# A change to a kernel

A Trainium2 kernel in raw Bass. Each change is traced through the code before it is run; then its result is given, and at the end why.

## The inputs

From the reference program:

~~~python
kernel_name = 'mk_xattn_ffn_d1_seqx_r8_828e6c'
~~~

The reference program's inputs, by name, type and shape:

~~~text
x: float32 [64, 128, 128]
ctx_768: float32 [64, 77, 96]
L0_xattn_q_w: float32 [128, 128]
L0_xattn_q_b: float32 [128]
L0_xattn_kv_w: float32 [96, 256]
L0_xattn_kv_b: float32 [256]
L0_xattn_proj_w: float32 [128, 128]
L0_xattn_proj_b: float32 [128]
L0_ffn_gamma: float32 [128]
L0_ffn_beta: float32 [128]
L0_ffn_router_w: float32 [8, 128]
L0_ffn_W1: float32 [8, 128, 512]
L0_ffn_W2: float32 [8, 512, 128]
~~~

## The kernel

This version passes the check below. Parts that the changes do not touch are left out, as marked.

~~~python
from contextlib import ExitStack
import concourse.bass as bass
from concourse import mybir
F = mybir.dt.float32
R = mybir.dt.float32r
U32 = mybir.dt.uint32
ALU = mybir.AluOpType
ACT = mybir.ActivationFunctionType
AX = mybir.AxisListType
NB, S, D = 64, 128, 128
CS, CD = 77, 96
H, HD = 16, 8
E, FF = 8, 512
BLK = 512
NBLK = (2 * NB * S + E * (BLK - 1)) // BLK
AREA = NB * S + BLK
K1 = 18
NYO = 8
ROW = 144
NC = NB // 4
TC = 4 * S
KC = 4 * CS
SCALE = float(HD) ** -0.5
# ... lines 24 to 30 stand in the diff
    def __getitem__(self, name):
        if name not in self.made:
            self.made[name] = self.ctx.enter_context(self.nc.semaphore("s_" + name))
        return self.made[name]
class Waiter:
    def __init__(self, eng, sems):
        self.eng, self.sems, self.met = eng, sems, {}
    def wait_ge(self, name, value):
        if value > self.met.get(name, 0):
            self.met[name] = value
            self.eng.wait_ge(self.sems[name], value)
def stage_order():
    at = lambda c, *names: [(n, c) for n in names] if 0 <= c < NC else []
    gap = lambda n: [None] * n
    def front(c0, i):
        c, n = c0 + 1, c0 + 2
        if i == 0:
            return at(c, "CT", "CH", "CL", "XT", "XP")
        if i == 1:
            return at(c, "KP", "QP", "KH") + at(n, "LX") + at(c, "KL", "QH", "QL") + [None]
        if i == 2:
            two = [("KG", c, 0), ("KG", c, 1), ("KG", c, 2), ("KG", c, 3), ("QG", c, 0), ("QG", c, 1)]
            return (two if 0 <= c < NC else []) + at(n, "A0", "A1", "A2") + (at(n, "WP") if n == 0 else [])
        two = [("QG", c, 2), ("QG", c, 3)]
# ... lines 55 to 64 stand in the diff
            out += [("SW", c, j)] + gap(5 if c < NC - 4 else 2)
        return out
    def table(k):
        return ([("TA", k, j) for j in range(13)] + gap(8) + [("TM", k), ("TE", k)] + [("TA", k, j) for j in range(13, 18) if k == 1])
    def counted(c):
        i = COUNTED.index(c)
        return ([("PD",)] if c == NC - 1 else []) + [("TN", i, j) for j in range(3)] + {NC - 4: table(1), NC - 1: table(2)}.get(c, [])
# ... lines 72 to 74 left out
    def put(step):
        if step:
            out.append(step)
            if step[:1] == ("TP",) and step[2] == 16:
                if blocks:
                    scatters.extend(("SW", step[1], j) for j in range(8))
                else:
                    tails[2] += gap(3) + rows(step[1])
            if step[:1] == ("TP",) and step[2] == 13 and step[1] in COUNTED:
# ... lines 84 to 88 left out
    for t in range(-8, NB + 4):
        c0, i = divmod(t, 4)
        if i == 1 and 0 <= c0 - 2 < NC:
            tails[0] += norms(c0 - 2)
        if i == 1 and 0 <= c0 - 3 < NC:
            tails[1] += router(c0 - 3)
        if t >= 4 and t % 6 == 4 and t // 6 < E:
            put(("WL", t // 6))
        if t >= 5 and t % 6 in (5, 0) and (t - 5) // 6 < E:
            put(("WS", (t - 5) // 6, 0 if t % 6 == 5 else 1))
        near = front(c0, i)
        steps = []
        if t % 2 == 1 and ok(t + 1):
            put(("KD", (t + 1) // 2))
# ... lines 103 to 109 stand in the diff
                steps.append((name, b, int(s[2:])) if s[2:] else (name, b))
        n = max(len(steps), 1)
        fed = 0
        for k in range(n):
            if k < len(steps):
# ... lines 115 to 121 left out
    tails[1] += gap(max(len(tails[0]) - len(tails[1]), 0) + 3) + router(NC - 2)
    tails[0] += norms(NC - 1)
    tails[1] += gap(max(len(tails[0]) - len(tails[1]), 0) + 5) + router(NC - 1)
# ... lines 125 to 128 left out
    for step in expert_steps():
        put(step)
        if step[0] in ("M1", "M2"):
# ... lines 132 to 135 left out
        if step[0] == "M1":
            late = step[1] >= (10 if step[2] == 3 else NBLK - 3)
# ... lines 138 to 142 left out
        if step[0] == "YT" and step[1] == NBLK - 1:
# ... lines 144 to 147 left out
BANKED = ("XT", "QP", "CT", "KP", "QG", "KG", "VP", "MT", "OT", "ON", "PR", "ZT", "RT", "LT", "RK", "TM")
def bank_uses(order):
# ... lines 150 to 153 left out
            k = 2 if late else n % 3
            uses[step] = (k, taken[k])
            taken[k] += 1
            n += 1
# ... lines 158 to 163 stand in the diff
    rest = list(range(NC))
    loaded = 0
    for k in range(4 * NBLK + LAG + 4):
        u, f = divmod(k, 4)
        if u < NBLK:
            out.append(("M1", u, f))
            if f == 3 and u + 3 < NBLK:
                out.append(("BW1", u + 3))
        if f == (3 if u < NBLK - 6 else 0) and 0 <= u - 2 < NBLK:
            out.append(("YT", u - 2))
        if f == 1 and u + 1 < NBLK:
            out.append(("BT", u + 1))
        k2 = k - LAG
        if 0 <= k2 < 4 * NBLK:
            u2, f2 = divmod(k2, 4)
            out.append(("M2", u2, f2))
            if f2 == 3:
                out.append(("YC", u2))
                if u2 + 3 < NBLK:
                    out.append(("BW2", u2 + 3))
        if f == 1 and u >= 2 and rest:
            out.append(("RL", rest.pop(0)))
        if f == 2 and u + 3 < NBLK:
            out.append(("BX", u + 3))
        if f == 0 and FIRST_SUM <= u < NBLK:
# ... lines 189 to 192 left out
            out.append(("YL", loaded))
            loaded += 1
    for c in range(loaded, NC + 2):
        if c < NC:
            out.append(("YL", c))
# ... lines 198 to 201 left out
def xattn_moe(nc, x, ctx_in, qw, qb, kw, kb, vw, vb, pw, pb, gam, bet, rwT, W1, W2, ident, sel, one24, iota, cst, tok, spare, out):
    st = ExitStack()
    with st:
        sems = Sems(nc, st)
# ... lines 206 to 208 left out
        xs = nc.dram_tensor("xs", (E * AREA + (E - 1) * BLK, ROW), F, kind="Internal").ap()
# ... lines 210 to 213 left out
        tri = tile(st, "tri", [128, 128])
        ones = tile(st, "ones", [128, 128])
        tri16 = tile(st, "tri16", [128, 16, 16])
        places = tile(st, "places", [128, 9])
        p512, eoff = places[:, 0:1], places[:, 1:9]
        eo2 = tile(st, "eo2", [128, 33])
        tokf = tile(st, "tokf", [128, 4], F, 2)
        dst = tile(st, "dst", [128, 4, 8])
        ws = tile(st, "ws", [128, 4, 512], R)
        idf = tile(st, "idf", [128, 128])
        selr = tile(st, "selr", [128, 16, 128], R)
        rwh, rwl = tile(st, "rw", [128, 128], R, 2)
        cols = tile(st, "cols", [128, 8])
        iot = tile(st, "iot", [128, 4, 8])
# ... lines 228 to 250 left out
        tsum = tile(st, "tsum", [128, 8], F, 2)
# ... lines 252 to 293 left out
        qd = tile(sa, "qd", [128, 2, 4, 4, S], R, 2)
        kd = tile(sa, "kd", [128, 2, 4, 4, CS], R, 2)
# ... lines 296 to 307 left out
        tris = tri16, tile(sb, "tri32", [128, 32, 32])
        cum = cum1, tris[1]
        xnb = tile(sb, "xnb", [128, TC], F, 2)
        gh, gl = tile(sb, "gh", [128, TC], R, 2), tile(sb, "gl", [128, TC], R, 2)
        sf = tile(sb, "sf", [128, TC], F, 3)
        sh = tile(sb, "sh", [128, TC], R, 6)
        sl = tile(sb, "sl", [128, TC], R, 6)
        w1 = [ws[:, 0:2, :]] + [t[:, :, :] for t in tile(sb, "w1o", [128, 2, 512], R, 2)]
        w2 = [ws[:, 2:4, :]] + [t[:, :, :] for t in tile(sb, "w2o", [128, 2, 512], R, 2)]
        yT = tile(sb, "yT", [128, TC], F, 2)
        yo = tile(sb, "yo", [128, 4, 128], F, NYO)
        w8 = tile(sb, "w8", [128, 4, 2, 8], F)
        w4 = tile(sb, "w4", [128, 4, 2], F, NYO + 4)
        to = tile(sb, "to", [128, 4], U32, NYO + 4)
        rr = tile(sb, "rr", [128, NC, TC])
        y0, y1 = tile(sb, "y0", [128, TC], F, 4), tile(sb, "y1", [128, TC], F, 4)
        sb.close()
        pt = lambda name, n: [st.enter_context(nc.psum_tensor(f"{name}{i}", [128, 512], F)) for i in range(n)]
        pm, ps, pT, po = pt("pm", 3), pt("ps", 2), pt("pt", 2), pt("po", 1)[0]
        order = stage_order()
        scored, layered, n, m = {}, {}, 0, 0
        for step in order:
            n += step[0] == "SC"
            m += step[0] == "M1"
            scored[step], layered[step] = n, m
        uses, taken_a = bank_uses(order)
# ... lines 334 to 339 stand in the diff
        rows_res = res.rearrange("b n d -> (b n) d")
        def bank(*step):
            s, n = uses[step]
            return pm[s], f"pm{s}", n
        def freed(*step):
            s, n = uses[step]
            return f"pm{s}", n + 1
        qc_done = lambda c, g: freed("QG", c, g)
        kc_done = lambda c, g: freed("KG", c, g)
        block = st.enter_context(nc.Block())
        @block.sync
        def _(eng):
            w = Waiter(eng, sems)
            def load(dst, src, name):
                eng.dma_start(dst, src).then_inc(sems[name], 16)
            def x_load(c):
                load(xin[c % 4][:, :, :], x[4 * c:4 * c + 4].rearrange("b n d -> n b d"), f"lx{c % 4}")
            def c_load(c):
                load(cin[c % 3][:, :, :], ctx_in[4 * c:4 * c + 4].rearrange("b m d -> m b d"), f"lc{c % 3}")
# ... lines 359 to 382 stand in the diff
                    load(kd[s][32 * j:32 * j + 24, :, :, j, :].rearrange("p i g m -> p (i g) m").bitcast(F),
                         kc[c % 2][32 * j:32 * j + 24, i:i + 2, :, :].rearrange("p i g m -> p (i g) m").bitcast(F), f"kd{s}")
            def QD(p):
# ... lines 386 to 392 stand in the diff
                    load(qd[s][32 * j:32 * j + 24, :, :, j, :].rearrange("p i g m -> p (i g) m").bitcast(F),
                         qc[c % 2][32 * j:32 * j + 24, i:i + 2, :, :].rearrange("p i g m -> p (i g) m").bitcast(F), f"qd{s}")
            def XS(c):
                w.wait_ge("xr", 4 * c + 4)
                load(res[4 * c:4 * c + 4].rearrange("b n d -> n b d"), xr[c % 2][:, :, :], f"sx{c % 2}")
            def WL(e_):
                s = e_ % 2
                w.wait_ge("wlo", 2 * (e_ - 1))
                load(wr[s][:, 0, :], W1[e_], f"wr{s}")
                load(wr[s][:, 1, :].rearrange("p (k d) -> p k d", k=4), W2v[e_], f"wr{s}")
            def WS(e_, k):
                if k:
                    w.wait_ge("wlo", 2 * e_ + 2)
                    load(wsd[e_].rearrange("a p w -> p a w"), ws[:, :, :].bitcast(F), "wst")
            def many(src, lo, hi, top):
                return list(nc.values_load_multi_w_load_instructions(src[0:1, lo:hi], engines=[mybir.EngineType.SP], min_val=0,
                                                                     max_val=top)[1])
            def PD():
                w.wait_ge("padi", 1)
                for at in many(padi, 0, E, E * AREA - BLK):
                    load(xs[bass.ds(at, BLK), :].rearrange("(p q) w -> p (q w)", p=128),
                         spare[0:BLK, :].rearrange("(p q) w -> p (q w)", p=128), "pads")
            at_row, at_exp = {}, {}
            def BX(u):
                if u not in at_row:
                    w.wait_ge("tab", 1 if u < K1 else 2)
                    top = min(u + 4, K1 if u < K1 else NBLK)
                    at_row.update(zip(range(u, top), many(offi, u, top, E * AREA + (E - 2) * BLK)))
                    at_exp.update(zip(range(u, top), many(ebi, u, top, E - 1)))
                    for s in range(2):
                        w.wait_ge(f"sw{s}", 128 * ((NC - 2 - s) // 2 if u < K1 else NC // 2))
                    if u >= K1:
                        w.wait_ge("pads", 16 * (E + 1))
                if u == 1:
                    w.wait_ge(*freed("PR", NB - 1))
                    load(flat(tris[1]), cst[:, 459:], "ld_b")
                w.wait_ge("bT", u - 2)
                w.wait_ge("w8", u - 2)
                load(flat(xb[u % 3]), xs[bass.ds(at_row[u], BLK), :].rearrange("(p q) w -> p (q w)", p=128), f"xb{u % 3}")
            def BW1(u):
                w.wait_ge("wst", 16 * E)
                w.wait_ge("wlo", 2 * E)
                w.wait_ge("M1", 4 * (u - 2))
                if u == 1:
                    w.wait_ge(*freed("PR", NB - 1))
                load(w1[u % 3].bitcast(F), wsd[bass.ds(at_exp[u], 1), 0:2].rearrange("e a p w -> p (e a) w"), f"w1{u % 3}")
            def BW2(u):
                w.wait_ge("M2", 4 * (u - 2))
                load(w2[u % 3].bitcast(F), wsd[bass.ds(at_exp[u], 1), 2:4].rearrange("e a p w -> p (e a) w"), f"w2{u % 3}")
            def RL(c):
                w.wait_ge(*freed("PR", NB - 1))
                w.wait_ge(f"sx{c % 2}", 16 * (c // 2 + 1))
                load(rr[:, c, :], lines(rows_res, c), "rr")
            def YL(c):
                k = c % 4
                w.wait_ge(f"so{k}", 16 * (c // 4))
                last = K1 + 7 if c < 8 else K1 + 12 if c < 12 else K1 + 16 if c < 14 else NBLK - 1
                for s in range(NYO):
                    w.wait_ge(f"ys{s}", 64 * ((last - s) // NYO + 1))
                load(y0[k][:, :], lines(ys[0:NB * S], c), f"cb{k}")
                load(y1[k][:, :], lines(ys[NB * S:2 * NB * S], c), f"cb{k}")
            x_load(0)
            load(idf[:, :], ident, "ld_id")
            c_load(0)
            for dst, src in ((wst[:, 0, :], qw), (wst[0:CD, 1, :], kw), (wst[:, 2, 0:8], rwT), (cols[:, 0:1], qb),
                             (cols[:, 1:2], kb), (cols[:, 4:5], one24)):
                load(dst, src, "ld_w")
# ... lines 460 to 473 stand in the diff
            for k in range(4):
                w.wait_ge(f"so{k}", 16 * (NC // 4))
        @block.tensor
        def _(eng):
            w = Waiter(eng, sems)
            def three(dst, wh, wl, xh_, xl, name):
                eng.matmul(dst, wl, xh_, start=True, stop=False)
                eng.matmul(dst, wh, xh_, start=False, stop=False)
                eng.matmul(dst, wh, xl, start=False, stop=True).then_inc(sems[name], 1)
            def XT(c):
                w.wait_ge("ld_id", 16)
                w.wait_ge("xh", 4 * c + 4)
                t, s, n = bank("XT", c)
                w.wait_ge(s, n)
                for i in range(4):
                    ins = eng.transpose(t[:, i * 128:(i + 1) * 128], xh[c % 2][:, i, :], idf[:, :])
                ins.then_inc(sems["xT"], 1)
            def QP(c):
                w.wait_ge("c_lo", 3)
                w.wait_ge(*freed("XT", c))
                t, s, n = bank("QP", c)
                w.wait_ge(s, n)
                three(t[:, :], qwh[:, :], qwl[:, :], xTh[:, :], xTl[:, :], "q")
            def CT(c):
                w.wait_ge("ld_id", 16)
                w.wait_ge(f"lc{c % 3}", 16 * (c // 3 + 1))
                t, s, n = bank("CT", c)
                w.wait_ge(s, n)
                for i in range(4):
                    ins = eng.transpose(t[0:CD, i * CS:(i + 1) * CS], cin[c % 3][:, i, :], idf[0:CS, 0:CS])
                ins.then_inc(sems["cT"], 1)
            def KP(c):
                w.wait_ge("cl", c + 1)
                t, s, n = bank("KP", c)
                w.wait_ge(s, n)
                three(t[:, 0:KC], kwh[:, :], kwl[:, :], ch[:, :], cl[:, :], "k")
            def QG(c, g):
# ... lines 511 to 516 left out
            def KG(c, g):
# ... lines 518 to 523 left out
            def VP(c):
                w.wait_ge("ld_v", N_LDV)
                w.wait_ge(*freed("CT", c))
                t, s, n = bank("VP", c)
                w.wait_ge(s, n)
                for i in range(4):
                    ins = eng.matmul(t[0:CS, i * 128:(i + 1) * 128], cf[c % 2][:, i * CS:(i + 1) * CS], vwf[:, :],
                                     start=True, stop=True)
                ins.then_inc(sems["v"], 1)
            def SC(b, g):
                c, i, p, k = b // 4, b % 4, b // 2, 4 * b + g
                w.wait_ge(*qc_done(c, g))
                w.wait_ge(f"kd{p % 2}", 64 * (p // 2 + 1))
# ... lines 537 to 539 left out
            def MT(b):
# ... lines 541 to 543 left out
                eng.transpose(t[0:16, 0:128], mx[b % 2][:, :], idf[:, :]).then_inc(sems["mT"], 1)
            def ST(b, g):
                c, i, p, k = b // 4, b % 4, b // 2, 4 * b + g
                w.wait_ge(f"nm{b % 2}", 16 * (b // 2 + 1))
                w.wait_ge(f"qd{p % 2}", 64 * (p // 2 + 1))
# ... lines 549 to 551 left out
            def PV(b, g):
                c, i, k = b // 4, b % 4, 4 * b + g
                w.wait_ge(*freed("VP", c))
                w.wait_ge("c_v", N_CV)
# ... lines 556 to 558 left out
                for j in range(4):
                    ins = eng.matmul(po[32 * j:32 * j + 9, g * 128:(g + 1) * 128], v9[c % 2][:, i * H + 4 * g + j, :],
                                     P[k % 4][:, j * S:(j + 1) * S], start=True, stop=True)
                ins.then_inc(sems["Og"], 1)
            def OT(b):
# ... lines 564 to 566 left out
                for g in range(4):
                    ins = eng.transpose(t[:, g * 128:(g + 1) * 128], osb[b % 2][:, g, :], idf[:, :])
                ins.then_inc(sems["oX"], 1)
            def ON(b):
                w.wait_ge(*freed("OT", b))
                t, s, n = bank("ON", b)
                w.wait_ge(s, n)
                eng.transpose(t[:, 0:128], on[b % 2][:, :], idf[:, :]).then_inc(sems["onT"], 1)
            def PR(b):
                w.wait_ge(*freed("ON", b))
# ... lines 577 to 579 left out
            def ZT(c):
# ... lines 581 to 583 left out
                for i in range(4):
                    ins = eng.transpose(t[:, i * 128:(i + 1) * 128], zz[c % 2][:, i, 0:128], idf[:, :])
                ins.then_inc(sems["zT"], 1)
            def RT(c):
# ... lines 588 to 590 left out
                three(t[:, :], rwh[:, :], rwl[:, :], zh[:, :], zl[:, :], "rt")
            def LT(c):
# ... lines 593 to 595 left out
                for i in range(4):
                    ins = eng.transpose(t[:, i * 8:(i + 1) * 8], lg[:, i * 128:(i + 1) * 128], idf[0:8, 0:8])
                ins.then_inc(sems["lT"], 1)
            def RK(c):
                w.wait_ge("ld_v", N_LDV)
                w.wait_ge("mcum", c + 1)
                w.wait_ge("tsum", c + 1)
                t, s, n = bank("RK", c)
                w.wait_ge(s, n)
                eng.matmul(t[:, 0:8], tri[:, :], mcum[:, 4, :], start=True, stop=False)
                ins = eng.matmul(t[:, 0:8], ones[:, :], tsum[c % 2][:, :], start=False, stop=True)
                if c in COUNTED:
                    w.wait_ge("tsum", c + 2)
                    ins = eng.matmul(t[:, 8:16], ones[:, :], tsum[(c + 1) % 2][:, :], start=True, stop=True)
                ins.then_inc(sems["rk"], 1)
            def TM(k):
                w.wait_ge("ta", 13 if k == 1 else 31)
                t, s, n = bank("TM", k)
                w.wait_ge(s, n)
                m = 10 * (K1 if k == 1 else NBLK - K1)
                eng.matmul(t[:, 0:m], ones[:, :], flat(diag)[:, 0:m], start=True, stop=True).then_inc(sems["tm"], 1)
            def BT(u):
# ... lines 618 to 624 stand in the diff
            def M1(u, f):
# ... lines 626 to 634 stand in the diff
                w.wait_ge("sl", k + 1)
                if k == 0:
                    w.wait_ge("pm0", before[0])
                    w.wait_ge("osb", NB)
                if f == 0:
                    w.wait_ge("yT", u - 1)
                t = (pm[0], po)[u % 2]
                fs = slice(f * 128, (f + 1) * 128)
                eng.matmul(t[:, :], w2[u % 3][:, 1, fs], sh[k % 6][:, :], start=(f == 0), stop=False)
                eng.matmul(t[:, :], w2[u % 3][:, 0, fs], sh[k % 6][:, :], start=False, stop=False)
# ... lines 645 to 657 stand in the diff
                      "OT": OT, "ON": ON, "PR": PR, "ZT": ZT, "RT": RT, "LT": LT, "RK": RK, "TM": TM, "BT": BT, "M1": M1, "M2": M2,
                      "YT": YT}
            for name, *at in order:
                if name in stages:
                    stages[name](*at)
# ... lines 663 to 668 stand in the diff
            def XT(c):
                t, s, _ = bank("XT", c)
# ... lines 671 to 679 stand in the diff
                w.wait_ge("q", c + 1)
                w.wait_ge("ql", c)
                eng.activation(qf[:, :], t[:, :], ACT.Identity, bias=cols[:, 0:1], scale=SCALE).then_inc(sems[s], 1)
            def CT(c):
                t, s, _ = bank("CT", c)
                w.wait_ge("cT", c + 1)
# ... lines 686 to 691 stand in the diff
                w.wait_ge("kl", c)
                eng.activation(kf[:, :], t[:, 0:KC], ACT.Identity, bias=cols[:, 1:2]).then_inc(sems[s], 1)
                if c == 0:
                    sel_copy(2)
                    sel_copy(3)
            def QG(c, g):
                t, s, _ = bank("QG", c, g)
                w.wait_ge("qc", 4 * c + g + 1)
                if c >= 2:
                    w.wait_ge("S", 16 * (c - 1))
                    for p in (2 * c - 4, 2 * c - 3):
                        w.wait_ge(f"qd{p % 2}", 64 * (p // 2 + 1))
                eng.copy(qc[c % 2][:, :, g, :], t[:, :].rearrange("p (i n) -> p i n", i=4)).then_inc(sems[s], 1)
            def KG(c, g):
                t, s, _ = bank("KG", c, g)
                w.wait_ge("kc", 4 * c + g + 1)
                if c >= 2:
                    w.wait_ge("T", 16 * (c - 1))
                    for p in (2 * c - 4, 2 * c - 3):
                        w.wait_ge(f"kd{p % 2}", 64 * (p // 2 + 1))
                eng.activation(kc[c % 2][:, :, g, :], t[:, 0:KC].rearrange("p (i n) -> p i n", i=4), ACT.Identity,
                               bias=cols[:, 4:5]).then_inc(sems[s], 1)
            def MT(b):
                t, s, _ = bank("MT", b)
                w.wait_ge("mT", b + 1)
# ... lines 717 to 722 stand in the diff
                eng.dma_start(qd[b // 2 % 2][24:25, b % 2, :, :, :].rearrange("p g j n -> p (g j) n").bitcast(F),
                              nm[b % 2][:, :].bitcast(F)).then_inc(sems[f"nm{b % 2}"], 16)
            def ST(b, g):
                k = 4 * b + g
                w.wait_ge("T", k + 1)
                w.wait_ge("Og", k - 3)
                eng.activation(P[k % 4][:, :], pT[k % 2][0:CS, :], ACT.Exp).then_inc(sems["p"], 1)
            def PV(b, g):
# ... lines 731 to 734 left out
                w.wait_ge("c_v", N_CV)
                eng.copy(osb[b % 2][:, :, :], po[:, :]).then_inc(sems["osb"], 1)
            def ON(b):
                t, s, _ = bank("ON", b)
                w.wait_ge("onT", b + 1)
                w.wait_ge("pr", b - 1)
                eng.copy(oT[b % 2][:, :], t[:, 0:128]).then_inc(sems[s], 1)
            def ZT(c):
                t, s, _ = bank("ZT", c)
                w.wait_ge("zT", c + 1)
                w.wait_ge("ld_v", N_LDV)
                w.wait_ge("zl", c - 1)
                eng.activation(xn[c % 2][:, :], t[:, :], ACT.Identity, bias=cols[:, 3:4],
                               scale=cols[:, 2:3]).then_inc(sems[s], 1)
            def RT(c):
# ... lines 750 to 752 left out
                eng.copy(lg[:, :], t[0:8, :]).then_inc(sems[s], 1)
# ... lines 754 to 756 left out
            def WS(e_, k):
# ... lines 758 to 760 left out
                eng.copy(ws[:, 2 * k, :], wr[s][:, k, :]).then_inc(sems["whi"], 1)
            def BT(u):
                w.wait_ge(*freed("PR", NB - 1))
                w.wait_ge("bT", u + 1)
                w.wait_ge("gl", u - 1)
# ... lines 766 to 772 stand in the diff
                w.wait_ge("M2", k - 5)
                eng.activation(sh[k % 6][:, :], t[:, :], ACT.Silu).then_inc(sems["sh"], 1)
            def YC(u):
                if SHARED <= u < FIRST_SUM:
                    return
                w.wait_ge("yT", u)
                w.wait_ge("M2", 4 * u + 4)
                w.wait_ge("yX", u - 1)
                eng.copy(yT[u % 2][:, :], (pm[0], po)[u % 2][:, :]).then_inc(sems["yT"], 1)
# ... lines 782 to 788 stand in the diff
                    stages[name](*at)
        @block.vector
        def _(eng):
            w = Waiter(eng, sems)
            def stats(c, k, src, *i4):
                if c >= 1:
                    w.wait_ge(f"mv{k}", 4 * c)
                for i in i4:
                    eng.bn_stats(bst[:, k, i, :], src[:, i, :]).then_inc(sems[f"bst{k}"], 1)
# ... lines 798 to 811 left out
            def WP(c):
# ... lines 813 to 816 left out
                eng.tensor_scalar(cols[:, 0:1], cols[:, 0:1], SCALE, None, ALU.mult).then_inc(sems["c_qb"], 1)
# ... lines 818 to 824 left out
            def XT(c):
                t, s, _ = bank("XT", c)
                w.wait_ge("xTh", c + 1)
                eng.tensor_tensor(xTl[:, :], t[:, :], xTh[:, :].bitcast(F), ALU.subtract).then_inc(sems[s], 1)
            def QH(c):
                w.wait_ge(*freed("QP", c))
# ... lines 831 to 835 left out
            def CH(c):
                w.wait_ge(*freed("CT", c))
# ... lines 838 to 842 left out
            def KH(c):
                w.wait_ge(*freed("KP", c))
                w.wait_ge("kc", 4 * c)
                eng.tensor_copy(kh[:, :], kf[:, :]).then_inc(sems["kh"], 1)
            def KL(c):
                w.wait_ge("kh", c + 1)
                eng.tensor_tensor(kl[:, :], kf[:, :], kh[:, :].bitcast(F), ALU.subtract).then_inc(sems["kl"], 1)
            def VP(c):
# ... lines 851 to 856 stand in the diff
                for i in range(4):
                    ins = eng.tensor_tensor(v9[c % 2][:, i * H:(i + 1) * H, 0:8],
                                            t[0:CS, i * 128:(i + 1) * 128].rearrange("p (h d) -> p h d", h=H),
                                            vbb[:, :].rearrange("p (h d) -> p h d", h=H), ALU.add)
                    if i == 3:
                        ins.then_inc(sems[s], 1)
# ... lines 863 to 868 left out
            def OT(b):
                t, s, _ = bank("OT", b)
                v = t[:, :].rearrange("p (h r) -> p h r", r=32)
                w.wait_ge("oX", b + 1)
                if b >= 2:
                    w.wait_ge(*freed("OT", b - 2))
# ... lines 875 to 877 left out
                eng.tensor_tensor(on[b % 2][:, :].rearrange("p (h d) -> p h d", d=8), v[:, :, 0:8],
                                  rd[b % 2][:, :].unsqueeze(2).to_broadcast([128, 16, 8]), ALU.mult).then_inc(sems[s], 1)
            def PR(b):
                c, i = b // 4, b % 4
                t, s, _ = bank("PR", b)
# ... lines 883 to 887 left out
            def B0(c):
                for b in range(4 * c, 4 * c + 4):
                    w.wait_ge(*freed("PR", b))
# ... lines 891 to 902 left out
            def ZH(c):
                w.wait_ge(*freed("ZT", c))
                w.wait_ge("rt", c)
                eng.tensor_copy(zh[:, :], xn[c % 2][:, :]).then_inc(sems["zh"], 1)
            def ZL(c):
# ... lines 908 to 922 left out
            def TP(c, k):
# ... lines 924 to 931 left out
                elif k == 2:
                    ready(c, "r4")
                    eng.tensor_tensor(p[:, 2, :, :], p[:, 1, :, :], r[:, 2, :].unsqueeze(2).to_broadcast([128, 4, 8]),
                                      ALU.mult).then_inc(sems["router"], 1)
# ... lines 936 to 946 left out
                elif k == 8:
                    ready(c, "r8")
                    w.wait_ge("ld_v", N_LDV)
# ... lines 950 to 952 left out
                elif k == 9:
                    ready(c, "oh")
                    w.wait_ge("c_v", N_CV)
                    eng.tensor_tensor(msk[:, 2:6, :], oh[b][:, 0, :, :], oh[b][:, 1, :, :], ALU.add).then_inc(sems["router"], 1)
                elif k == 10:
                    ready(c, "msk")
                    w.wait_ge("ld_t", 16)
# ... lines 960 to 963 left out
                    eng.tensor_tensor(zz[b][:, :, 128:136], msk[:, 2:6, :], p[:, 2, :, :], ALU.mult).then_inc(sems["wd"], 1)
# ... lines 965 to 967 left out
                elif k == 11:
# ... lines 969 to 972 left out
                    eng.tensor_tensor(zz[b][:, :, 136:144], msk[:, 2:6, :], dst[:, :, :], ALU.mult).then_inc(sems["wd"], 1)
                    eng.tensor_scalar(tokf[(c + 1) % 2][:, :], tokf[b][:, :], float(TC), None, ALU.add).then_inc(sems["router"], 1)
                elif k == 12:
                    w.wait_ge("mcum", c + 1)
                    w.wait_ge("tsum", c + 1)
                    eng.tensor_tensor(tsum[(c + 1) % 2][:, :], tsum[c % 2][:, :], mcum[:, 4, :], ALU.add).then_inc(sems["tsum"], 1)
                elif k == 13:
# ... lines 980 to 985 left out
                    if c in COUNTED:
                        eng.tensor_tensor(cnt[:, COUNTED.index(c), :], t[:, 8:16], eoff[:, :], ALU.subtract).then_inc(sems[s], 1)
                elif k == 14:
                    w.wait_ge(*freed("RK", c))
                    eng.tensor_tensor(psel[:, :, :, :], oh[b][:, :, :, :], pos[:, :, :].unsqueeze(1).to_broadcast([128, 2, 4, 8]),
                                      ALU.mult).then_inc(sems["router"], 1)
# ... lines 992 to 998 left out
            def WS(e_, k):
# ... lines 1000 to 1003 left out
            def TN(i, j):
                c = COUNTED[i]
                dst = (near[:, :], mid[:, :], span[0][:, 16:24], far[:, :], span[1][:, 32:40])[i]
                if j == 0:
                    w.wait_ge(*freed("RK", c))
                    eng.tensor_scalar(cnti[:, 0, :], cnt[:, i, :], 0 if i == 2 else BLK - 1, None, ALU.add).then_inc(sems["tn"], 1)
# ... lines 1010 to 1013 left out
                else:
                    w.wait_ge("tn", 3 * i + 2)
                    eng.tensor_copy(dst, cnti[:, 1, :]).then_inc(sems["tn"], 1)
            def TA(k, j):
# ... lines 1018 to 1020 left out
                step = lambda ins: ins.then_inc(sems["ta"], 1)
                if j == 0:
                    w.wait_ge("tn", 9 if k == 1 else 15)
                    if k == 2:
                        w.wait_ge(*freed("PR", NB - 1))
# ... lines 1026 to 1040 left out
                elif j == 5:
                    if k == 2:
                        eng.tensor_scalar(gone[1][:, 32:33], upto[1][:, 32:33], -1.0, None, ALU.mult).then_inc(sems["tx"], 1)
# ... lines 1044 to 1080 left out
            def BT(u):
                s = u % 2
                w.wait_ge(*freed("PR", NB - 1))
# ... lines 1084 to 1086 left out
                eng.tensor_tensor(w8[:, :, :, :], xb[u % 3][:, :, 128:144].rearrange("p q (a e) -> p q a e", a=2),
                                  tab[:, u, 2:10].unsqueeze(1).unsqueeze(1).to_broadcast([128, 4, 2, 8]), ALU.mult).then_inc(sems["w8"], 1)
                w.wait_ge("xnb", u + 1)
                w.wait_ge("M1", 4 * (u - 1))
                eng.tensor_copy(gh[s][:, :], xnb[s][:, :]).then_inc(sems["gh"], 1)
                w.wait_ge("gh", u + 1)
                eng.tensor_tensor(gl[s][:, :], xnb[s][:, :], gh[s][:, :].bitcast(F), ALU.subtract).then_inc(sems["gl"], 1)
                w.wait_ge("w8", u + 1)
                if u >= NYO + 4:
                    w.wait_ge(f"ys{(u - 4) % NYO}", 64 * ((u - 4) // NYO))
                eng.tensor_reduce(w4[u % (NYO + 4)][:, :, :].rearrange("p q a -> p (q a)"), w8[:, :, :, :].rearrange("p q a e -> p (q a) e"),
                                  AX.X, ALU.add).then_inc(sems["w4"], 1)
                w.wait_ge("w4", u + 1)
                eng.tensor_copy(to[u % (NYO + 4)][:, :], w4[u % (NYO + 4)][:, :, 1]).then_inc(sems["to"], 1)
            def M1(u, f):
                k = 4 * u + f
                w.wait_ge("sf", k + 1)
                w.wait_ge("sh", k + 1)
                w.wait_ge("M2", k - 5)
                eng.tensor_tensor(sl[k % 6][:, :], sf[k % 3][:, :], sh[k % 6][:, :].bitcast(F), ALU.subtract).then_inc(sems["sl"], 1)
            def YC(u):
                if not SHARED <= u < FIRST_SUM:
                    return
                s = u % 2
                w.wait_ge("yT", u)
                w.wait_ge("M2", 4 * u + 4)
                w.wait_ge("yX", u - 1)
                eng.tensor_copy(yT[s][:, :], (pm[0], po)[s][:, :]).then_inc(sems["yT"], 1)
            def YT(u):
                s = u % 2
                w.wait_ge("yX", u + 1)
# ... lines 1118 to 1124 stand in the diff
                w.wait_ge(f"cb{k}", 32 * (c // 4 + 1))
                eng.tensor_tensor(y1[k][:, :], y1[k][:, :], y0[k][:, :], ALU.add).then_inc(sems["ya"], 1)
                w.wait_ge("ya", c + 1)
                w.wait_ge("rr", 16 * NC)
                eng.tensor_tensor(y0[k][:, :], y1[k][:, :], rr[:, c, :], ALU.add).then_inc(sems["yr"], 1)
            eng.memset(po[:, :], 0.0).then_inc(sems["c_v"], 1)
            eng.memset(nhalf[:, :], -0.5).then_inc(sems["c_v"], 1)
            for i in range(2):
                eng.memset(v9[i][:, :, :], 1.0).then_inc(sems["c_v"], 1)
                eng.memset(osb[i][:, :, :], 0.0).then_inc(sems["c_v"], 1)
            eng.memset(ones[:, :], 1.0).then_inc(sems["c_v"], 1)
            eng.memset(msk[:, 0:2, :], 0.0).then_inc(sems["c_v"], 1)
            eng.memset(msum[:, 0:2, :], 0.0).then_inc(sems["c_v"], 1)
            eng.memset(mcum[:, 0, :], 0.0).then_inc(sems["c_v"], 1)
            for i in range(2):
                eng.memset(past[i][:, 0:1], 1.0).then_inc(sems["c_v"], 1)
# ... lines 1141 to 1148 stand in the diff
                      "YC": YC, "YT": YT, "YA": YA}
            for name, *at in order:
                if name in stages:
                    stages[name](*at)
# ... lines 1153 to 1161 stand in the diff
                w.wait_ge(f"mv{k}", 4 * c + 4)
                eng.tensor_scalar(ve[b][:, k, :], mv[b][:, k, :, 1], EPS, None, ALU.add).then_inc(sems[f"ve{k}"], 1)
                eng.tensor_scalar(ng[b][:, k, :], mv[b][:, k, :, 0], -1.0, None, ALU.mult).then_inc(sems[f"nm_{k}"], 1)
                w.wait_ge(f"ve{k}", c + 1)
                eng.tensor_tensor(rs[b][:, k, :], ve[b][:, k, :], nhalf[:, :], ALU.pow).then_inc(sems[f"rs{k}"], 1)
            def apply(c, k, dst, src, name):
                b = c % 2
                w.wait_ge(f"rs{k}", c + 1)
                for i in range(4):
                    eng.tensor_scalar(dst[:, i, :], src[:, i, :], ng[b][:, k, i:i + 1], rs[b][:, k, i:i + 1], ALU.add,
                                      ALU.mult).then_inc(sems[name], 1)
            def A2(c):
                moments(c, 0)
# ... lines 1175 to 1182 stand in the diff
                for i in range(4):
                    eng.tensor_tensor(xin[c % 4][:, i, :], xin[c % 4][:, i, :], pbb[:, :], ALU.add).then_inc(sems["xp"], 1)
            def B2(c):
                moments(c, 1)
# ... lines 1187 to 1199 left out
            def XR(c):
# ... lines 1201 to 1206 left out
            def pace(*step):
                w.wait_ge("S", scored[step])
                w.wait_ge("M1", layered[step])
            def SW(c, j):
# ... lines 1211 to 1215 left out
                at = bass.IndirectOffsetOnAxis(ap=idx[b][:, j:j + 1], axis=0)
                eng.indirect_dma_start(out=xs, out_offset=at, in_=zz[b][:, j % 4, :], in_offset=None).then_inc(sems[f"sw{b}"], 16)
            def SA(u, q):
                pace("SA", u, q)
                w.wait_ge("yo", u + 1)
# ... lines 1221 to 1227 stand in the diff
                    stages[name](*at)
def _selectors():
    import numpy as np
    sel = np.zeros((128, 16, 128), np.float32)
# ... lines 1232 to 1238 left out
def _constants():
    import numpy as np
    tri = np.triu(np.ones((128, 128), np.float32), 1)
    line = np.arange(128, dtype=np.float32).reshape(128, 1)
    tril = lambda n: np.tril(np.ones((n, n), np.float32)).reshape(n * n)
    off = np.arange(E, dtype=np.float32) * AREA
    rows = np.concatenate([tril(16), [0.0], off, off, off, off, off, [E * AREA], np.tile(np.arange(E), 4), [E - 1],
                           tril(32)]).astype(np.float32)
    out = np.concatenate([tri, np.broadcast_to(rows, (128, len(rows)))], axis=1)
    out[:, 384:385] = line * BLK
# ... lines 1249 to 1253 left out
def _spare_rows():
    import numpy as np
    rows = np.zeros((E, BLK, ROW), np.float32)
    line = np.arange(BLK).reshape(BLK, 1)
    rows[0, :, 136:144] = 2 * NB * S + BLK * np.arange(E).reshape(1, E) + line
    for k in range(1, E):
        rows[k, :, 136:144] = 2 * NB * S + BLK * (E - 1 + k) + line
    return rows.reshape(E * BLK, ROW)
def kernel(**inputs):
# ... lines 1263 to 1270 left out
    iota = np.broadcast_to(np.arange(8, dtype=np.float32), (128, 4, 8))
# ... lines 1272 to 1290 left out
~~~

## The check

Each version is built for the chip and then run in the instruction-level simulator with its race detector on. The run must end, and the outputs must be finite and agree with the reference within bounds. A version can fail by a data race, a semaphore race, a deadlock, NaN or inf, wrong values, a read of memory that it has not written, or a refusal by the build. The simulator fills memory that was never written with NaN and refuses most reads of bytes that still belong to an earlier tile. The race detector takes semaphore waits and drains, with what follows from them, as order. Queue order serves between TensorE's matmuls and transposes, except in the row-tile case below; on another engine it does not order a compute instruction's write after an earlier compute instruction's read, whatever the distance. It also counts as data races, when nothing orders them, two engines on one PSUM bank and 32-partition quadrant, reads included; two matmuls from different row tiles of one tiling mode into one bank and quadrant; and two Pool instructions in which different Q7 cores both read or both write the same 16 partitions, the cores being counted from each operand's start partition. A wait on an engine's compute instruction covers its earlier compute instructions. Most reads of SBUF or PSUM bytes last written under another tensor's name are refused, padding included.

## Change 1, to the kernel above

~~~diff
--- before.py
+++ after.py
@@ -24,7 +24,7 @@
 EPS = 1e-5
 TEMP = 1.5
 N_LDW, N_LDV, N_CV = 6 * 16, 13 * 16, 15
-SLOTS = "SC0 Pv2 ST0 ON SC1 Pv3 ST1 MT SC2 ST2 PR Pu0 OT SC3 ST3 Pu1"
+SLOTS = "SC0 Pv2 ST0 ON SC1 Pv3 ST1 MT SC2 ST2 MD PR Pu0 OT SC3 ST3 Pu1"
 class Sems:
     def __init__(self, nc, ctx):
         self.nc, self.ctx, self.made = nc, ctx, {}
@@ -55,10 +55,10 @@
         return (two if 0 <= c < NC else []) + at(c, "VP") + at(n, "XH")
     def norms(c):
         return (at(c, "B0", "B1", "B2") + gap(5) + at(c, "B3") + gap(12) + at(c, "C0", "C1", "C2") + gap(5) + at(c, "C3")
-                + at(c, "XR") + gap(12) + at(c, "XS", "ZT") + gap(4) + at(c, "ZH", "ZL"))
+                + at(c, "XR") + gap(12 if c < NC - 2 else 24) + at(c, "XS", "ZT") + gap(4) + at(c, "ZH", "ZL"))
     def router(c):
         return (gap(6 if c >= NC - 2 else 0) + at(c, "RT") + gap(6) + at(c, "LT") + gap(1) + at(c, "LS") + gap(2) + at(c, "LE") + gap(3)
-                + [("TP", c, k) for k in range(13)] + gap(8 if c >= NC - 3 else 1) + at(c, "RK") + gap(2) + [("TP", c, k) for k in range(13, 17)])
+                + [("TP", c, k) for k in range(13)] + gap(8 if c >= NC - 4 else 1) + at(c, "RK") + gap(2) + [("TP", c, k) for k in range(13, 17)])
     def rows(c):
         out = []
         for j in range(8):
@@ -103,7 +103,7 @@
         if t % 2 == 0 and ok(t):
             steps.append(("QD", t // 2))
         of = {"SC": ("SC", t), "ST": ("ST", t - 2), "Pv": ("PV", t - 3), "Pu": ("PV", t - 2), "ON": ("ON", t - 4),
-              "MT": ("MT", t - 1), "PR": ("PR", t - 4), "OT": ("OT", t - 3)}
+              "MT": ("MT", t - 1), "MD": ("MD", t - 1), "PR": ("PR", t - 4), "OT": ("OT", t - 3)}
         for s in SLOTS.split():
             name, b = of[s[:2]]
             if ok(b):
@@ -158,6 +158,7 @@
     return uses, taken
 LAG = 3
 SHARED = 10
+NARROW = 4 * (SHARED + 3)
 FIRST_SUM = 29
 def expert_steps():
     out = [("BX", 0), ("BW1", 0), ("BW2", 0), ("BX", 1), ("BW1", 1), ("BW2", 1), ("BX", 2), ("BW1", 2), ("BW2", 2), ("BT", 0)]
@@ -334,6 +335,10 @@
         before = bank_uses(order[:order.index(("BT", 0))])[1]
         flat = lambda t: t[:, :, :].rearrange("p a b -> p (a b)")
         hid = ps + pT
+        turned = lambda u: pT[1] if u < SHARED else pm[2]
+        hid_of = lambda k: hid[k % 3] if k < NARROW else hid[k % 4]
+        def hid_free(k):
+            return next((j + 1 for j in range(k - 1, -1, -1) if hid_of(j) is hid_of(k)), 0)
         W2v = W2.rearrange("e (k p) d -> e p k d", p=128)
         lines = lambda a, c: a[TC * c:TC * (c + 1), :].rearrange("(p q) d -> p (q d)", p=128)
         rows_out = out.rearrange("b n d -> (b n) d")
@@ -359,24 +364,25 @@
             def LX(c):
                 if c >= 4:
                     w.wait_ge(*freed("PR", 4 * (c - 4) + 3))
+                if c >= 2:
+                    w.wait_ge("nm0", 16 * (2 * (c - 2) + 1))
                 if c >= 1:
                     x_load(c)
                 if c >= 3:
                     w.wait_ge("cT", c - 2)
                 if c >= 1:
                     c_load(c)
+                if 4 <= c < 4 + E:
+                    rows_ = slice((c - 4) * (E - 1) * BLK // E, (c - 3) * (E - 1) * BLK // E)
+                    load(xs[E * AREA:, :][rows_, :].rearrange("(p q) w -> p (q w)", q=4), spare[BLK:, :][rows_, :].rearrange("(p q) w -> p (q w)", q=4), "pads")
             def sel_load(g):
                 w.wait_ge("c_sel", g - 1)
                 load(stg[g % 2][:, :, :], sel[:, 4 * g - 8:4 * g - 4, :], f"ld_sel{g % 2}")
-            def XT(c):
-                if c == 0:
-                    sel_load(2)
-                    sel_load(3)
             def KD(p):
                 c, i, s = p // 2, 2 * (p % 2), p % 2
                 for g in range(4):
                     w.wait_ge(*kc_done(c, g))
-                w.wait_ge("c_kd", s + 1)
+                w.wait_ge(*(("c_kd", 1), ("c_kz", 7))[s])
                 if p >= 2:
                     w.wait_ge("S", 8 * (p - 1))
                 for j in range(4):
@@ -386,7 +392,7 @@
                 c, i, s = p // 2, 2 * (p % 2), p % 2
                 for g in range(4):
                     w.wait_ge(*qc_done(c, g))
-                w.wait_ge("c_qd", s + 1)
+                w.wait_ge(*(("c_qd", 1), ("c_qz", 8))[s])
                 if p >= 2:
                     w.wait_ge("T", 8 * (p - 1))
                 for j in range(4):
@@ -460,14 +466,15 @@
             for g in range(2):
                 load(stg[g][:, :, :], sel[:, 8 + 4 * g:12 + 4 * g, :], f"ld_sel{g}")
             for dst, src in ((vwf[:, :], vw), (pwf[:, :], pw), (vbb[:, :], vb), (pbb[:, :], pb), (cols[:, 2:3], gam),
-                             (cols[:, 3:4], bet), (iot[:, :, :], iota), (tri[:, :], cst[:, 0:128]),
-                             (flat(tri16), cst[:, 128:384]), (places[:, :], cst[:, 384:393]),
+                             (cols[:, 3:4], bet), (iot[:, :, :], iota), (places[:, :], cst[:, 384:393])):
+                load(dst, src, "ld_v")
+            sel_load(2)
+            sel_load(3)
+            for dst, src in ((tri[:, :], cst[:, 0:128]), (flat(tri16), cst[:, 128:384]),
                              (eo2[:, :], cst[:, 393:426]), (pair[0][:, 1, :], cst[:, 426:442]), (pair[1][:, 1, :], cst[:, 426:459])):
                 load(dst, src, "ld_v")
             load(tokf[0][:, :], tok, "ld_t")
-            load(xs[E * AREA:, :].rearrange("(p q) w -> p (q w)", q=4), spare[BLK:, :].rearrange("(p q) w -> p (q w)", q=4), "pads")
-            w.wait_ge("ld_t", 16)
-            stages = {"LX": LX, "XT": XT, "KD": KD, "QD": QD, "XS": XS, "WL": WL, "WS": WS, "PD": PD, "BX": BX, "BW1": BW1, "BW2": BW2, "RL": RL, "YL": YL}
+            stages = {"LX": LX, "KD": KD, "QD": QD, "XS": XS, "WL": WL, "WS": WS, "PD": PD, "BX": BX, "BW1": BW1, "BW2": BW2, "RL": RL, "YL": YL}
             for name, *at in order:
                 if name in stages:
                     stages[name](*at)
@@ -618,7 +625,6 @@
                 w.wait_ge(f"xb{u % 3}", 16 * (u // 3 + 1))
                 w.wait_ge("pm1", before[1])
                 w.wait_ge("xnb", u)
-                w.wait_ge("yo", min(u - 3, SHARED))
                 for q in range(4):
                     ins = eng.transpose(pm[1][:, q * 128:(q + 1) * 128], xb[u % 3][:, q, 0:128], idf[:, :])
                 ins.then_inc(sems["bT"], 1)
@@ -626,9 +632,11 @@
                 k = 4 * u + f
                 w.wait_ge(f"w1{u % 3}", 16 * (u // 3 + 1))
                 w.wait_ge("gl", u + 1)
-                w.wait_ge("sh", k - 3)
+                w.wait_ge("sh", hid_free(k))
+                if k >= NARROW:
+                    w.wait_ge("yo", SHARED)
                 fs = slice(f * 128, (f + 1) * 128)
-                three(hid[k % 4][:, :], w1[u % 3][:, 0, fs], w1[u % 3][:, 1, fs], gh[u % 2][:, :], gl[u % 2][:, :], "M1")
+                three(hid_of(k)[:, :], w1[u % 3][:, 0, fs], w1[u % 3][:, 1, fs], gh[u % 2][:, :], gl[u % 2][:, :], "M1")
             def M2(u, f):
                 k = 4 * u + f
                 w.wait_ge(f"w2{u % 3}", 16 * (u // 3 + 1))
@@ -645,13 +653,11 @@
                 eng.matmul(t[:, :], w2[u % 3][:, 0, fs], sl[k % 6][:, :], start=False, stop=(f == 3)).then_inc(sems["M2"], 1)
             def YT(u):
                 w.wait_ge("yT", u + 1)
-                if u < SHARED:
-                    w.wait_ge("xnb", min(u + 4, NBLK))
-                else:
+                w.wait_ge("yo", u)
+                if u >= SHARED:
                     w.wait_ge("pm2", taken_a[2])
-                    w.wait_ge("yo", u)
                 for q in range(4):
-                    ins = eng.transpose(pm[1 if u < SHARED else 2][:, q * 128:(q + 1) * 128], yT[u % 2][:, q * 128:(q + 1) * 128], idf[:, :])
+                    ins = eng.transpose(turned(u)[:, q * 128:(q + 1) * 128], yT[u % 2][:, q * 128:(q + 1) * 128], idf[:, :])
                 ins.then_inc(sems["yX"], 1)
             w.wait_ge("c_v", N_CV)
             stages = {"XT": XT, "QP": QP, "CT": CT, "KP": KP, "QG": QG, "KG": KG, "VP": VP, "SC": SC, "MT": MT, "ST": ST, "PV": PV,
@@ -663,6 +669,10 @@
         @block.scalar
         def _(eng):
             w = Waiter(eng, sems)
+            def kd_clear(a, b):
+                flat_kd = kd[1][:, :, :, :, :].rearrange("p i g j m -> p (i g j m)")
+                for k in range(a, b):
+                    eng.copy(flat_kd[:, 352 * k:352 * (k + 1)], po[:, 0:352]).then_inc(sems["c_kz"], 1)
             def sel_copy(g):
                 w.wait_ge(f"ld_sel{g % 2}", 16 * (g // 2 + 1))
                 eng.copy(selr[:, (4 * g + 8) % 16:(4 * g + 8) % 16 + 4, :], stg[g % 2][:, :, :]).then_inc(sems["c_sel"], 1)
@@ -671,9 +681,6 @@
                 w.wait_ge("xT", c + 1)
                 w.wait_ge("q", c)
                 eng.copy(xTh[:, :], t[:, :]).then_inc(sems["xTh"], 1)
-                if c == 0:
-                    sel_copy(0)
-                    sel_copy(1)
             def QP(c):
                 t, s, _ = bank("QP", c)
                 w.wait_ge("c_qb", 1)
@@ -686,6 +693,11 @@
                 if c >= 2:
                     w.wait_ge("v", c - 1)
                 eng.copy(cf[c % 2][:, :], t[0:CD, 0:KC]).then_inc(sems[s], 1)
+                if c == 0:
+                    kd_clear(0, 3)
+                    sel_copy(0)
+                    sel_copy(1)
+                    kd_clear(3, 7)
             def KP(c):
                 t, s, _ = bank("KP", c)
                 w.wait_ge("k", c + 1)
@@ -717,6 +729,7 @@
                 if b >= 2:
                     w.wait_ge(f"nm{b % 2}", 16 * (b // 2))
                 eng.copy(nm[b % 2][:, :], t[0:16, 0:128]).then_inc(sems[s], 1)
+            def MD(b):
                 w.wait_ge(*freed("MT", b))
                 w.wait_ge("c_qd", b // 2 % 2 + 1)
                 w.wait_ge("T", 4 * (b - 3))
@@ -766,7 +779,7 @@
                 eng.activation(xnb[u % 2][:, :], pm[1][:, :], ACT.Identity, bias=cols[:, 3:4], scale=cols[:, 2:3]).then_inc(sems["xnb"], 1)
             def M1(u, f):
                 k = 4 * u + f
-                t = hid[k % 4]
+                t = hid_of(k)
                 w.wait_ge("M1", k + 1)
                 w.wait_ge("sl", k - 2)
                 eng.activation(sf[k % 3][:, :], t[:, :], ACT.Silu).then_inc(sems["sf"], 1)
@@ -782,7 +795,11 @@
             def YS(c):
                 w.wait_ge("yr", c + 1)
                 eng.dma_start(lines(rows_out, c), y0[c % 4][:, :]).then_inc(sems[f"so{c % 4}"], 16)
-            stages = {"XT": XT, "QP": QP, "CT": CT, "KP": KP, "QG": QG, "KG": KG, "MT": MT, "ST": ST, "PV": PV, "ON": ON, "ZT": ZT,
+            w.wait_ge("c_v", 1)
+            flat_qd = qd[1][:, :, :, :, :].rearrange("p i g j n -> p (i g j n)")
+            for k in range(8):
+                eng.copy(flat_qd[:, 512 * k:512 * (k + 1)], po[:, :]).then_inc(sems["c_qz"], 1)
+            stages = {"XT": XT, "QP": QP, "CT": CT, "KP": KP, "QG": QG, "KG": KG, "MT": MT, "MD": MD, "ST": ST, "PV": PV, "ON": ON, "ZT": ZT,
                       "RT": RT, "LE": LE, "WS": WS, "BT": BT, "M1": M1, "YC": YC, "YS": YS}
             for name, *at in order:
                 if name in stages:
@@ -851,6 +868,8 @@
                 t, s, _ = bank("VP", c)
                 w.wait_ge("v", c + 1)
                 w.wait_ge("ld_v", N_LDV)
+                if c == 0:
+                    eng.tensor_scalar(tsum[0][:, :], eoff[:, :], 1.0 / 128, None, ALU.mult).then_inc(sems["tsum"], 1)
                 w.wait_ge("c_v", N_CV)
                 if c >= 2:
                     w.wait_ge("Og", 16 * (c - 1))
@@ -1118,7 +1137,7 @@
                 w.wait_ge("w4", u + 1)
                 if u >= NYO:
                     w.wait_ge(f"ys{u % NYO}", 64 * (u // NYO))
-                eng.tensor_tensor(yo[u % NYO][:, :, :], pm[1 if u < SHARED else 2][:, :].rearrange("p (q d) -> p q d", q=4),
+                eng.tensor_tensor(yo[u % NYO][:, :, :], turned(u)[:, :].rearrange("p (q d) -> p q d", q=4),
                                   w4[u % (NYO + 4)][:, :, 0:1].to_broadcast([128, 4, 128]), ALU.mult).then_inc(sems["yo"], 1)
             def YA(c):
                 k = c % 4
@@ -1141,8 +1160,6 @@
                 eng.memset(upto[i][:, 0:1], 0.0).then_inc(sems["c_v"], 1)
             eng.memset(past[1][:, 33:34], 0.0).then_inc(sems["c_v"], 1)
             eng.memset(span[0][:, 0:8], 0.0).then_inc(sems["c_v"], 1)
-            w.wait_ge("ld_v", N_LDV)
-            eng.tensor_scalar(tsum[0][:, :], eoff[:, :], 1.0 / 128, None, ALU.mult).then_inc(sems["tsum"], 1)
             stages = {"A0": A0, "A1": A1, "A2": A2, "WP": WP, "XT": XT, "QH": QH, "QL": QL, "CH": CH, "CL": CL, "KH": KH, "KL": KL,
                       "VP": VP, "SC": SC, "OT": OT, "PR": PR, "B0": B0, "B1": B1, "B2": B2, "C0": C0, "C1": C1, "C2": C2,
                       "ZH": ZH, "ZL": ZL, "LT": LT, "LS": LS, "TP": TP, "WS": WS, "TN": TN, "TA": TA, "TE": TE, "BT": BT, "M1": M1,
@@ -1153,9 +1170,6 @@
         @block.gpsimd
         def _(eng):
             w = Waiter(eng, sems)
-            def clear(i):
-                eng.memset(kd[i][:, :, :, :, :].bitcast(F), 0.0).then_inc(sems["c_kd"], 1)
-                eng.memset(qd[i][:, :, :, :, :].bitcast(F), 0.0).then_inc(sems["c_qd"], 1)
             def moments(c, k):
                 b = c % 2
                 w.wait_ge("c_v", N_CV)
@@ -1175,8 +1189,6 @@
             def XH(c):
                 w.wait_ge("xT", c - 1)
                 apply(c, 0, xh[c % 2], xin[c % 4], "xh")
-                if c == 0:
-                    clear(1)
             def XP(c):
                 w.wait_ge("ld_v", N_LDV)
                 w.wait_ge("xh", 4 * c + 4)
@@ -1221,7 +1233,8 @@
                 w.wait_ge("to", u + 1)
                 at = bass.IndirectOffsetOnAxis(ap=to[u % (NYO + 4)][:, q:q + 1], axis=0)
                 eng.indirect_dma_start(out=ys, out_offset=at, in_=yo[u % NYO][:, q, :], in_offset=None).then_inc(sems[f"ys{u % NYO}"], 16)
-            clear(0)
+            eng.memset(kd[0][:, :, :, :, :].bitcast(F), 0.0).then_inc(sems["c_kd"], 1)
+            eng.memset(qd[0][:, :, :, :, :].bitcast(F), 0.0).then_inc(sems["c_qd"], 1)
             stages = {"A2": A2, "XH": XH, "XP": XP, "B2": B2, "B3": B3, "C2": C2, "C3": C3, "XR": XR, "SW": SW, "SA": SA}
             for name, *at in order:
                 if name in stages:
~~~

### Trace

1. The diff in order.
- SLOTS gains "MD"; `norms` and `router` gaps change; `of` maps MD to `t - 1`.
- `NARROW = 52`, `turned`, `hid_of` and `hid_free` are added, over banks ps0, ps1, pt0, pt1 and pm2.
- LX gains a `nm0` wait and, for c = 4 to 11, an eighth of the spare rows on `pads`. The single preamble `pads` load goes, and so does the SP wait on `ld_t`.
- SP's XT stage goes; `sel_load(2)` and `sel_load(3)` move into the preamble, between two groups of `ld_v` loads.
- KD and QD wait on `c_kd`/`c_qd` for slot 0 and `c_kz`/`c_qz` for slot 1.
- BT on TensorE loses its `yo` wait; M1 uses `hid_free`; YT changes its waits and bank.
- ScalarE gains `kd_clear` and a qd[1] clear, both copying zeros from `po`; `sel_copy(0)` and `sel_copy(1)` move from XT(0) to CT(0).
- MT on ScalarE is split: the copy to `nm` stays, and the waits and DMA become MD.
- VectorE's first `tsum` moves into VP(0).
- GpSimd loses `clear(i)`: kd[0] and qd[0] are still memset there, kd[1] and qd[1] are not.

2. The new clears. kd[1] has 2·4·4·77 = 2464 elements per partition, and 7·352 = 2464. qd[1] has 2·4·4·128 = 4096 = 8·512. Each source is at most 512 fp32 of `po`, one bank, read by ScalarE, which may read PSUM and write SBUF. `po` is zeroed by VectorE's first memset, and ScalarE waits `c_v` 1, which that memset gives. The counts 7 and 8 match `("c_kz", 7)` and `("c_qz", 8)`. Sizes and legality hold.

3. Is the preamble of SP free of a cycle? `sel_load(2)` waits `c_sel` 1, given by `sel_copy(0)` in ScalarE's CT(0). CT(0) needs `cT` 1, which needs `ld_id` 16 and `lc0` 16, both loaded before. `sel_copy(0)` needs `ld_sel0` 16, also loaded before. TensorE first waits `c_v` 15; VectorE's memsets no longer sit behind an `ld_v` wait, and the qd clear needs only `c_v` 1. In `front`, CT precedes XT for a chunk, so nothing printed on ScalarE stands before CT(0) but those clears. No cycle here.

4. `ld_v` count. First group: vwf, pwf, vbb, pbb, gam, bet, iot, places = 8. Second: tri, tri16, eo2, two pairs = 5. The total of 13 equals N_LDV / 16.

5. LX's new wait: for c = 2 it is `nm0` ≥ 16·1, given by MD(0)'s DMA. LX(2) is put at t = 1. MD(0) comes at t = 1 and needs MT(0), which follows SC of b = 0. KD(0) is put at t = -1 and QD(0) at t = 0, ahead of LX(2) on SP. MD(0) waits `c_qd` at 0 // 2 % 2 + 1 = 1, given by the GpSimd memset of qd[0]. `T` ≥ -12 is skipped by the Waiter. MD(0) goes through.

6. Who now satisfies the other `c_qd` waits? Before the change `clear(i)` incremented `c_kd` and `c_qd` once each for i = 0, then again in XH(0) for i = 1, so `c_qd` reached 2. After the change the increments printed are `eng.memset(qd[0]...).then_inc(sems["c_qd"], 1)` alone: one instruction, outside any loop. The qd[1] clears increment `c_qz`. So `c_qd` ends at 1.

QD was moved to `(("c_qd", 1), ("c_qz", 8))[s]`, and KD likewise, so those are consistent. MD keeps the context line `w.wait_ge("c_qd", b // 2 % 2 + 1)`. By hand:
- b = 0 and b = 1: value 1, met.
- b = 2: 2 // 2 % 2 + 1 = 2.
- b = 3: 2; b = 4: 1 again.

For b = 2, does the Waiter drop the wait? `met["c_qd"]` is 1, and 2 > 1, so `eng.wait_ge(sems["c_qd"], 2)` is emitted on ScalarE. Nothing increments the semaphore a second time.

7. Is MD(2) really in ScalarE's program? `of` gives `("MD", t - 1)`, so at t = 3 it is ("MD", 2), appended since b = 2 is a valid batch. The new `stages` dictionary of ScalarE has `"MD": MD`. The queue of ScalarE then stops in MD(2). Its later ST exponentials, PV copies and evacuations never run. TensorE's ST(2, g) waits `nm0` ≥ 32, which is MD(2)'s own DMA, so TensorE stops as well; SP's waits on later `S`, `T` and freed banks follow. GpSimd cannot free this, since its only `c_qd` increment has been spent. The left-out GpSimd lines, 1187 to 1215 in part, belong to B3, C2, C3, XR and SW and are untouched by the diff; an increment of `c_qd` in them would already have run the passing code's count above its two clears. The finding is a wait that no printed instruction can meet.

8. `pads`: PD gives 8 loads of 16, LX now gives another 8, 256 in all, while BX waits 16·(E + 1) = 144. That wait can pass with part of the loads outstanding, a completion count that the Trainium skill's DMA page says does not tell which bytes have landed. It is a possible race, but LX(4) first waits for PR(3), which sits after the t = 3 stop, so it is never reached.

9. The later expert hunks: `hid_of` cycles ps0, ps1, pt0 until k = 52, then four banks. At k = 52 the bank is ps0, last used at k = 51 (51 % 3 = 0), and `hid_free` gives 52. At k = 55, pt1 has no earlier M1 use, so 0, and the `yo` ≥ 10 wait covers YT's uses for u < 10. This closes by its waits.

10. Weighing: the `pads` threshold is a possible fault late in the run; the `c_qd` ≥ 2 wait of MD(2) is certain on every schedule and is met in the third batch. No data hazard seen comes before it. The forecast is that ScalarE waits for ever and the run deadlocks.

Verdict before the run: it deadlocks (chance of passing: 3 in 100).

### Result

The version deadlocked.

~~~text
DeadlockException: Deadlock detected!
simulate(): machine quiescent with 9 timeline(s) still parked — deadlock:
  Core 0: ACT is stuck at I-8413 (DMACopy, kernel.py:736): s_c_qd (Sem116) is 1 and must be >= 2. Everything found on this core that adds to it has run; PL I-15486 (Memset, kernel.py:1237) is the last in program order.
  Core 0: PE is stuck at I-2551 (EventSemaphore, just before kernel.py:557): s_nm0 (Sem120) is 16 and must be >= 32. ACT I-8413 (DMACopy, kernel.py:736) would add 16, but ACT is stuck at it; 30 more instructions would add to it.
  Core 0: SP is stuck at I-140 (DMACopy, kernel.py:359): s_nm0 (Sem120) is 16 and must be >= 48. ACT I-8413 (DMACopy, kernel.py:736) would add 16, but ACT is stuck at it; 30 more instructions would add to it.
  Core 0: DVE is stuck at I-11353 (TensorReduce, kernel.py:886): s_S (Sem125) is 17 and must be >= 18. PE I-2562 (Matmult, kernel.py:545) would add 1, but comes 8 instructions after I-2551, where PE is stuck; 238 more instructions would add to it.
  Core 0: PL is stuck at I-15536 (TensorScalarPtr, kernel.py:1177): s_mv0 (Sem217) is 12 and must be >= 16. DVE I-11429 (BNStatsAggregate, kernel.py:821) would add 1, but comes 45 instructions after I-11353, where DVE is stuck; 51 more instructions would add to it.
~~~

## Trying a fix

Step 6 found this. ACT I-8413 is MD(2)'s DMA, held by `w.wait_ge("c_qd", b // 2 % 2 + 1)`: `s_c_qd` is 1 and 2 is asked, PL I-15486 being its last increment. The repair names `c_qz` 8 for slot 1. Step 8's `pads` threshold, 144 of 256, is the same slip.

~~~diff
--- before.py
+++ after.py
@@ -429,5 +429,5 @@
                         w.wait_ge(f"sw{s}", 128 * ((NC - 2 - s) // 2 if u < K1 else NC // 2))
                     if u >= K1:
-                        w.wait_ge("pads", 16 * (E + 1))
+                        w.wait_ge("pads", 16 * 2 * E)
                 if u == 1:
                     w.wait_ge(*freed("PR", NB - 1))
@@ -732,5 +732,5 @@
             def MD(b):
                 w.wait_ge(*freed("MT", b))
-                w.wait_ge("c_qd", b // 2 % 2 + 1)
+                w.wait_ge(*(("c_qd", 1), ("c_qz", 8))[b // 2 % 2])
                 w.wait_ge("T", 4 * (b - 3))
                 eng.dma_start(qd[b // 2 % 2][24:25, b % 2, :, :, :].rearrange("p g j n -> p (g j) n").bitcast(F),
~~~

MD now waits for the one memset of qd[0], or for the eight copies that clear qd[1]; ScalarE issues those before its stages, so no cycle arises. `pads` reaches 256 from eight loads in LX and eight in PD, likely all placed before the expert steps. What remains is a fault hidden behind the third batch, in the new bank rotation or in the later waits of LX. A pass is more likely than not. Chance of passing: 77 in 100.

The patched version passed the check.

The run confirms that the `c_qd` wait was the deadlock; it was not run on a chip. The patch cures it and gives up no part of the change. That 256 passes shows SP reaches all sixteen `pads` loads before that wait; no run tested this hunk alone. The forecast's "all placed before the expert steps" is wrong for PD: the left-out lines place the counting tail that holds it among the expert steps, before BX(18).

## Why change 1 failed

The deciding rule comes from the code and the message: a wait above the sum of all increments never passes. Before the change, GpSimd's `clear(1)` gave `c_qd` its second increment after the memset of qd[1], so the wait for 2 both passed and held the row-24 DMA behind that clear. The Trainium skill's page on debugging hangs names unsatisfiable semaphore waits as a usual cause of kernel hangs, so a chip would hang too (not run).

The trace in hindsight. The forecast was right. Step 6 decided it by counting the increments left for `c_qd` and running MD's wait for b = 2; step 7 placed MD(2) at t = 3 and named ST(2)'s `nm0` wait of 32, which the message prints. Step 3 says wrongly that VectorE's memsets "no longer" sit behind an `ld_v` wait. They stood ahead of that wait before the change too, and only the `tsum` instruction and the stages stood behind it; the step's conclusion does not need this. Step 7 is loose on SP: it names later waits on `S`, `T` and freed banks, while the message shows SP parked on `s_nm0`, at the wait that the diff adds to LX. Step 6 leans in part on left-out GpSimd lines, and the message settles that doubt. Step 8's possible race was never reached in the failing run. Its arithmetic holds, and the patched version waits for all 256; whether 144 alone would have failed was not run.

To carry over. When a clear moves to another engine under a new semaphore, list every wait on the old semaphore, including those in code that the same diff splits into a new stage, and compare each threshold with the increments that remain.
